# A change to a kernel

A Trainium2 kernel in raw Bass. Each change is traced through the code before it is run; then its result is given, and at the end why.

## The inputs

From the reference program:

~~~python
kernel_name = 'mk_perceiver_d4_seqx_r8_5ab344'
~~~

The reference program's inputs, by name, type and shape:

~~~text
x: float32 [1, 128, 512]
ctx_4096: float32 [1, 2048, 512]
mask_BxSxS2_ff0: float32 [1, 128, 2048]
mask_1x1xSxS2_ff0: float32 [1, 1, 128, 2048]
L0_xattn_Wq: float32 [512, 512]
L0_xattn_bq: float32 [512]
L0_xattn_Wk: float32 [512, 512]
L0_xattn_bk: float32 [512]
L0_attn_wq: float32 [512, 4096]
L0_attn_wk: float32 [512, 1024]
L0_attn_wv: float32 [512, 1024]
L0_attn_wo: float32 [4096, 512]
L0_ffn_lora_A: float32 [8, 16, 512]
L0_ffn_lora_B: float32 [8, 512, 16]
L0_ffn_W: float32 [512, 512]
L0_ffn_bias: float32 [512]
L0_ffn_lora_weights: float32 [8]
L1_xattn_Wq_w: float32 [512, 512]
L1_xattn_Wq_b: float32 [512]
L1_xattn_Wk_w: float32 [512, 512]
L1_xattn_Wk_b: float32 [512]
L1_xattn_fn_w: float32 [512]
L1_xattn_qn_w: float32 [512]
L1_xattn_kn_w: float32 [512]
L1_attn_in_proj_w: float32 [18560, 512]
L1_attn_conv_w: float32 [10240, 1, 4]
L1_attn_conv_b: float32 [10240]
L1_attn_dt_bias: float32 [128]
L1_attn_D: float32 [128]
L1_attn_norm_w: float32 [8192]
L1_attn_out_proj_w: float32 [512, 8192]
L1_ffn_W_base: float32 [512, 512]
L1_ffn_b_base: float32 [512]
L1_ffn_W_gate: float32 [8, 512]
L1_ffn_W_thr: float32 [512]
L1_ffn_b_thr: float32 [1]
L1_ffn_A_w: float32 [8, 16, 512]
L1_ffn_B_w: float32 [8, 512, 16]
L2_xattn_wq: float32 [512, 4096]
L2_xattn_wk: float32 [512, 1024]
L2_xattn_wv: float32 [512, 1024]
L2_xattn_wo: float32 [4096, 512]
L2_attn_wq: float32 [512, 512]
L2_attn_wk: float32 [128, 512]
L2_attn_wv: float32 [128, 512]
L2_attn_wo: float32 [512, 512]
L2_ffn_gate_w: float32 [8, 512]
L2_ffn_gate_b: float32 [8]
L2_ffn_expert_w: float32 [8, 512, 512]
L2_ffn_expert_b: float32 [8, 512]
L3_xattn_Wq: float32 [4096, 512]
L3_xattn_Wk: float32 [1024, 512]
L3_xattn_Wv: float32 [1024, 512]
L3_xattn_Wo: float32 [512, 4096]
L3_xattn_q_norm_w: float32 [128]
L3_xattn_k_norm_w: float32 [128]
L3_attn_weight_qkv: float32 [6144, 512]
L3_attn_weight_proj: float32 [512, 4096]
L3_ffn_W_base: float32 [512, 512]
L3_ffn_b_base: float32 [512]
L3_ffn_enc0: float32 [32, 512]
L3_ffn_enc1: float32 [8, 512]
L3_ffn_coefs0: float32 [3, 512, 32]
L3_ffn_coefs1: float32 [3, 512, 8]
L3_ffn_mask0: bool [3, 512, 32]
L3_ffn_mask1: bool [3, 512, 8]
~~~

## The kernel

This version passes the check below. Parts that the changes do not touch are left out, as marked.

~~~python
from contextlib import ExitStack
import numpy as np
import concourse.bass as bass
from concourse import mybir
F32 = mybir.dt.float32
U8 = mybir.dt.uint8
ACT = mybir.ActivationFunctionType
ALU = mybir.AluOpType
AX_X = mybir.AxisListType.X
P = 128
D = 512
DC = D // P
# ... lines 13 to 30 left out
    def filled(self, name, i=0):
        return self.prog.sem("filled_" + self.at[name][0]), self.value(name, i)
    def drained(self, name, i=0):
        return self.prog.sem("drained_" + self.at[name][0]), self.value(name, i) + 1
    def room(self, name, i=0):
        return self.prog.sem("drained_" + self.at[name][0]), self.value(name, i)
    def fill(self, name):
        return self.prog.sem("filled_" + self.at[name][0])
    def drain(self, name):
        return self.prog.sem("drained_" + self.at[name][0])
    def done(self, name, i=0):
        return self.prog.sem(self.at[name][0]), self.value(name, i)
    def mark(self, name):
        return self.prog.sem(self.at[name][0])
    def loaded(self, name, i=0):
        return self.prog.sem(self.at[name][0]), self.value(name, i) * 16
    def before(self, sem, i=0, kind=""):
# ... lines 48 to 73 left out
E8 = 8
# ... lines 75 to 90 left out
        self.bank = [ctx.enter_context(nc.psum_tensor(f"bank{b}", [P, 512], F32)) for b in range(4, 8)]
# ... lines 92 to 95 left out
        self.xnT = self.area("xnT").rearrange("p (o t) -> p o t", o=DC)
# ... lines 97 to 101 left out
        self.ahead = Ahead(self, "l2x", self.area("pack1", 1700, 4772))
# ... lines 103 to 106 left out
    def ps(self, b):
        return self.wide[:, 512 * b:512 * b + 512] if b < 4 else self.bank[b - 4][:, :]
# ... lines 109 to 112 left out
def heads(ap, h):
    return ap.rearrange("p (h n) -> p h n", h=h)
def per_head(ap, n):
    return ap.unsqueeze(2).broadcast_to([ap.shape[0], ap.shape[1], n])
# ... lines 117 to 122 stand in the diff
    def sp(self, sp):
# ... lines 124 to 155 left out
    def ln_pe(self, pe, ph):
        k = self.k
        pe.wait_ge(*ph.done("ln_xn"))
        pe.wait_ge(*ph.room("ln"))
        self.turn(pe, k.ps(4), k.xn, DC).then_inc(ph.fill("ln"), 1)
    def ln_act(self, act, ph):
# ... lines 162 to 178 stand in the diff
        for j, name in enumerate(names):
            pe.wait_ge(*ph.room(name))
            self.turn(pe, self.k.ps(int(ph.at[name][0])), probs[:, j * 512:(j + 1) * 512], 4).then_inc(ph.fill(name), 1)
class Ahead:
# ... lines 183 to 196 left out
    def load_second(self, eng):
        for j in range(3):
            kv = self.k.dram[self.source][4 + j][:, 2048:3072].rearrange("p (o n) -> p o n", o=DC)
            for part in range(2):
                eng.dma_start(self.second[part][:, :, j * P:(j + 1) * P], kv[:, 2 * part:2 * part + 2, P:2 * P]).then_inc(self.weights_sem(1), 16)
# ... lines 202 to 208 left out
    def load(self, eng, half):
        for j in range(4):
            kv = self.k.dram[self.source][4 * half + j][:, 2048:3072].rearrange("p (o n) -> p o n", o=DC)
            eng.dma_start(self.wv[:, :, j * P:(j + 1) * P], kv[:, :, P:2 * P]).then_inc(self.weights_sem(), 16)
    def pe(self, pe, u):
        k, (ph, event, i), t = self.k, self.home[u], u % KT
        n = self.groups(u) * P
        out = k.ps(int(ph.at[event][0]))[:, 0:n]
        pe.wait_ge(*context_loaded(k))
        if self.second and u >= KT:
            pe.wait_ge(self.weights_sem(1), 96)
        else:
            pe.wait_ge(self.weights_sem(), 64 * (1 + u // KT))
        pe.wait_ge(*ph.room(event, i))
        for o in range(DC):
            last = pe.matmul(out, k.ctxT[:, o, t * P:(t + 1) * P], self.weights(u // KT, o, n), start=o == 0, stop=o == DC - 1)
        last.then_inc(ph.fill(event), 1)
    def act(self, act, u):
        k, (ph, event, i), half, t = self.k, self.home[u], u // KT, u % KT
        act.wait_ge(*ph.filled(event, i))
        if u >= 2:
            act.wait_ge(self.stored_sem(u), 16 * (u // 2))
        n = self.groups(u)
        stage = self.stage[u % 2][:, 0:n * P]
        act.activation(stage, k.ps(int(ph.at[event][0]))[:, 0:n * P], ACT.Copy).then_inc(ph.drain(event), 1)
        act.wait_ge(*ph.drained(event, i))
        dst = self.out[4 * half:4 * half + n, :, t * P:(t + 1) * P].rearrange("g p n -> p g n")
        act.dma_start(dst, heads(stage, n)).then_inc(self.stored_sem(u), 16)
# ... lines 237 to 239 left out
class L0Xattn(Layer):
    TURNS = ["t0", "t1", "t2", "t3"]
    def __init__(self, k):
        super().__init__(k)
        self.y = self.p = Phase(k, [("load_wq", "load_pack0"), ("load_wk", "load_l0x_keys"), ("load_bias", "load_l0x_biases"), ("load_ctxT0", "load_ctxT0"), ("load_ctxT1", "load_ctxT1"), ("load_ctxT2", "load_ctxT2"), ("load_ctxT3", "load_ctxT"), ("load_ctx", "load_ctx")] + LN_EVENTS + [
            ("q_0", "5"), ("q_1", "6"), ("qT_0", "4"), ("qT_1", "7"), ("q2_0", "5"), ("q2_1", "6"), ("q2T_0", "4"), ("q2T_1", "7"),
            ("s", "0"), ("shift", "shift"), ("a0", "6"), ("a1", "5"), ("t0", "4"), ("t1", "5"), ("t2", "4"), ("t3", "5"), ("y", "7")])
        k.ahead.host(self.p, "a0", [0])
        k.ahead.host(self.p, "a1", [1])
# ... lines 249 to 252 left out
        self.q, self.qT, self.q2, self.q2T = w[:, 0:512], heads(w[:, 512:1024], DC), w[:, 1024:1536], heads(w[:, 1536:2048], DC)
# ... lines 254 to 257 left out
    def sp(self, sp):
# ... lines 259 to 262 left out
        for c in range(4):
            block = slice(512 * c, 512 * c + 512)
            sp.dma_start(k.ctxT[:, :, block], whole[:, :, block]).then_inc(self.p.mark(f"load_ctxT{c}"), 16)
        k.ahead.load(sp, 0)
        sp.dma_start(k.area("ctx"), k.dram["ctx"]).then_inc(self.p.mark("load_ctx"), 16)
# ... lines 268 to 276 left out
    def pe(self, pe):
# ... lines 278 to 280 left out
        pe.wait_ge(k.sem("load_const"), 16)
        self.ln_pe(pe, p)
        self.warm(pe, 0, 4)
        pe.wait_ge(*p.drained("ln"))
        pe.wait_ge(*p.loaded("load_wq"))
        for h in range(2):
            pe.wait_ge(*p.room(f"q_{h}"))
            self.quarter(pe, h, k.xnT, self.wq, (0, 1, 2, 3)).then_inc(p.fill(f"q_{h}"), 1)
        for h in range(2):
            self.turn_half(pe, h, "q", "qT", self.q)
        pe.wait_ge(*p.loaded("load_wk"))
        pe.wait_ge(*p.drained("qT_0"))
        for h in range(2):
            pe.wait_ge(*p.room(f"q2_{h}"))
            self.quarter(pe, h, self.qT, self.wk, (0, 1))
        pe.wait_ge(*p.drained("qT_1"))
        for h in range(2):
            self.quarter(pe, h, self.qT, self.wk, (2, 3)).then_inc(p.fill(f"q2_{h}"), 1)
# ... lines 299 to 301 left out
        for c in range(4):
            pe.wait_ge(*p.loaded(f"load_ctxT{c}"))
# ... lines 304 to 312 left out
        pe.wait_ge(*p.loaded("load_ctx"))
# ... lines 314 to 317 left out
            last = pe.matmul(k.ps(7), self.probsT[:, t, :], k.ctxN[:, t, :], start=t == 0, stop=t == KT - 1)
        last.then_inc(p.fill("y"), 1)
    def act(self, act):
        k, p = self.k, self.p
        self.ln_act(act, p)
        for name, out in (("qT", self.qT), ("q2T", self.q2T)):
            for h in range(2):
                act.wait_ge(*p.filled(f"{name}_{h}"))
                act.activation(out[:, 2 * h:2 * h + 2, :], heads(k.ps((4, 7)[h])[:, 0:256], 2), ACT.Copy).then_inc(p.drain(f"{name}_{h}"), 1)
        act.wait_ge(*p.done("shift"))
        act.activation(self.probs, k.wide[:, :], ACT.Exp, bias=self.b, scale=self.scale, accum_out=self.sum).then_inc(p.drain("s"), 1)
        k.ahead.act(act, 0)
        k.ahead.act(act, 1)
        for j in (1, 3):
            name = self.TURNS[j]
            act.wait_ge(*p.filled(name))
            act.activation(self.probsT[:, 4 * j:4 * j + 4, :], heads(k.ps(5), 4), ACT.Copy).then_inc(p.drain(name), 1)
        if "L1x" in k.layers:
            k.layers["L1x"].act_context(act)
    def dve(self, v):
        k, p = self.k, self.p
        self.ln_dve_late(v, p)
        v.wait_ge(*p.loaded("load_bias"))
        for h in range(2):
            half = slice(256 * h, 256 * h + 256)
            v.wait_ge(*p.filled(f"q_{h}"))
# ... lines 344 to 355 left out
        v.tensor_scalar(self.b, self.c, self.m, self.scale, ALU.subtract, ALU.mult).then_inc(p.mark("shift"), 1)
# ... lines 357 to 364 left out
        v.wait_ge(*p.drained("y"))
# ... lines 366 to 372 stand in the diff
        self.w, self.a = (pack[:, C_L0F[n]].rearrange("p (o n) -> p o n", o=DC) for n in ("w", "a"))
# ... lines 374 to 376 left out
    def sp(self, sp):
# ... lines 378 to 380 left out
        sp.dma_start(k.area("work", 3584, 3584 + C_L0F["all"]), k.dram["l0f"]).then_inc(self.p.mark("load_pack"), 16)
    def pe(self, pe):
# ... lines 383 to 392 stand in the diff
        self.turn(pe, k.ps(4), self.h, 1).then_inc(p.fill("hT"), 1)
        pe.wait_ge(*p.drained("hT"))
        pe.matmul(k.ps(7), self.hT, self.b, start=False, stop=True).then_inc(p.fill("y"), 1)
    def act(self, act):
        k, p = self.k, self.p
        k.ahead.act(act, 19)
        act.wait_ge(*p.filled("h"))
        act.activation(self.h, k.ps(5)[:, 0:P], ACT.Copy).then_inc(p.drain("h"), 1)
# ... lines 401 to 407 stand in the diff
# ... lines 408 to 413 left out
class SelfAttention(Layer):
    PROJECT = [("load_qkv", "load_qkv"), ("q", "0"), ("kv", "1"), ("v", "v_ready"), ("qT", "queries_turned"), ("kT", "keys_turned")]
    ATTEND = [("load_wo", "load_wo"), ("s", "2"), ("shift", "shift"), ("exp", "exp"), ("norm", "norm"),
# ... lines 417 to 431 left out
        self.wkv = self.wqkv[:, C_QKV["kv"]].rearrange("p (o n) -> p o n", o=DC)
# ... lines 433 to 435 left out
        self.qn, self.qT, self.tmp, self.probs, self.probsT, self.oT, kk = (nxt() for _ in range(7))
        self.tabs = k.area("pack1", 5000, 5000 + C_ROPE_Q["all"])
        self.cosT, self.sinT = k.area("pack1", 5200, 5328), k.area("pack1", 5328, 5456)
        self.kn, self.kT, self.v, self.tmpk = (kk[:, j * P:(j + 1) * P] for j in range(4))
# ... lines 440 to 444 left out
        src = k.dram["l0a"]
# ... lines 446 to 460 left out
    def pe_queries(self, pe, ph, g=0):
# ... lines 462 to 471 left out
    def pe_keys(self, pe, ph, g=0):
# ... lines 473 to 477 left out
        self.project(pe, k.ps(1)[:, P:2 * P], self.wkv[:, :, P:2 * P], P).then_inc(ph.fill("kv"), 1)
    def first_group(self, ph):
        return ph is self.first
    def pe_scores(self, pe, ph, g=0):
# ... lines 482 to 488 left out
    def pe_probs(self, pe, ph, g=0):
# ... lines 490 to 492 left out
    def pe_attend(self, pe, ph, g=0):
# ... lines 494 to 496 left out
        pe.matmul(self.k.ps(6), self.v, self.probsT, start=True, stop=True).then_inc(ph.fill("oT"), 1)
    def pe_out(self, pe, ph, g=0, stop=False):
# ... lines 499 to 504 left out
    def pe(self, pe):
        k = self.k
        k.ahead.pe(pe, 2)
        self.ln_pe(pe, self.first)
        pe.wait_ge(*self.first.loaded("load_rope"))
        pe.wait_ge(*self.first.room("tab"))
        self.turn(pe, k.ps(3), self.tabs, 1).then_inc(self.first.fill("tab"), 1)
        pe.wait_ge(*self.last.room("y"))
        pe.matmul(k.ps(7), k.zeros, k.xn, start=True, stop=False, skip_group_check=True)
        pe.wait_ge(*self.first.drained("ln"))
        self.pe_queries(pe, self.first)
        self.pe_keys(pe, self.first)
        k.ahead.pe(pe, 3)
        for g in range(GROUPS - 1):
            self.pe_scores(pe, self.body, g)
            if g < GROUPS - 2:
                k.ahead.pe(pe, 4 + 2 * g)
            self.pe_queries(pe, self.body, g)
            self.pe_probs(pe, self.body, g)
            self.pe_attend_and_keys(pe, self.body, g)
            k.ahead.pe(pe, 5 + 2 * g if g < GROUPS - 2 else 16)
            self.pe_out(pe, self.body, g).then_inc(self.body.mark("part"), 1)
        self.pe_scores(pe, self.last)
        k.ahead.pe(pe, 17)
        self.pe_probs(pe, self.last)
        k.ahead.pe(pe, 18)
        self.pe_attend(pe, self.last)
        self.pe_out(pe, self.last, stop=True).then_inc(self.last.fill("y"), 1)
# ... lines 533 to 535 left out
    def act_values(self, act, ph, g=0):
# ... lines 537 to 540 left out
    def act_exp(self, act, ph, g=0):
        act.wait_ge(*ph.done("shift", g))
        act.activation(self.probs, self.probs, ACT.Exp).then_inc(ph.mark("exp"), 1)
    def act_probs_T(self, act, ph, g=0):
        act.wait_ge(*ph.filled("pT", g))
        act.activation(self.probsT, self.k.ps(3), ACT.Copy).then_inc(ph.drain("pT"), 1)
    def act(self, act):
        k = self.k
        k.ahead.act(act, 2)
        self.ln_act(act, self.first)
        self.act_values(act, self.first)
        k.ahead.act(act, 3)
        for g in range(GROUPS - 1):
            self.act_exp(act, self.body, g)
            if g < GROUPS - 2:
                k.ahead.act(act, 4 + 2 * g)
            self.act_probs_T(act, self.body, g)
            self.act_values(act, self.body, g)
            k.ahead.act(act, 5 + 2 * g if g < GROUPS - 2 else 16)
            if g == GROUPS - 3:
                k.ahead.load(act, 1)
        self.act_exp(act, self.last)
        k.ahead.act(act, 17)
        self.act_probs_T(act, self.last)
        k.ahead.act(act, 18)
    def dve_rope(self, v, src, out, product, tmp, n, drain):
        low, high, both = slice(0, HALF), slice(HALF, P), slice(0, P)
# ... lines 568 to 575 left out
        bank, f = self.k.ps(3)[:, 0:P], self.first
# ... lines 577 to 582 left out
    def dve_queries(self, v, ph, g=0):
        v.wait_ge(*ph.filled("q", g))
        self.dve_rope(v, self.k.ps(0), self.qT, self.qn, self.tmp, PER_GROUP, (ph.drain("q"), ph.drained("q", g))).then_inc(ph.mark("qT"), 1)
    def dve_keys(self, v, ph, g=0):
        v.wait_ge(*ph.filled("kv", g))
        self.dve_rope(v, self.k.ps(1)[:, 0:P], self.kT, self.kn, self.tmpk, 1, (ph.drain("kv"), ph.drained("kv", g))).then_inc(ph.mark("kT"), 1)
    def dve_softmax_shift(self, v, ph, g=0):
# ... lines 590 to 597 left out
    def dve_softmax_norm(self, v, ph, g=0):
# ... lines 599 to 604 left out
    def dve_out_T(self, v, ph, g=0):
# ... lines 606 to 648 left out
        self.probs, self.q, self.qT, self.q2T = w[:, 0:2048], w[:, 2048:2560], w[:, 2560:3072], w[:, 3072:3584]
# ... lines 650 to 717 left out
                self.turn(pe, k.ps(6), self.q, DC).then_inc(p.fill("qT"), 1)
# ... lines 719 to 752 left out
        for name, bank, src in ((f"ra{c}", 4, self.rfk), (f"rb{c}", 5, self.rk)):
# ... lines 754 to 766 left out
    def act(self, act):
        k, p = self.k, self.p
        if "L0x" not in k.layers:
            self.act_context(act)
        for c in range(DC):
            act.wait_ge(*p.filled(f"wkn{c}"))
            act.activation(self.wkn[:, c, :], k.ps(c), ACT.Copy).then_inc(p.drain(f"wkn{c}"), 1)
        for i in range(DC):
            act.wait_ge(*p.filled(f"form{i}"))
            own, rest = slice(i * P, (i + 1) * P), slice((i + 1) * P, D)
            if i < DC - 1:
                act.activation(self.form[:, i, rest], k.ps(i)[:, rest], ACT.Copy, scale=2.0)
            act.activation(self.form[:, i, own], k.ps(i)[:, own], ACT.Copy).then_inc(p.drain(f"form{i}"), 1)
        self.ln_act(act, p)
        act.wait_ge(*p.filled("line"))
        act.activation(self.line, k.ps(5), ACT.Copy, scale=2.0).then_inc(p.drain("line"), 1)
        for c in range(DC):
            s = slice(512 * c, 512 * c + 512)
            act.wait_ge(*p.filled(f"ra{c}"))
            act.activation(self.row_a[:, s], k.ps(4), ACT.Copy).then_inc(p.drain(f"ra{c}"), 1)
            act.wait_ge(*p.filled(f"rb{c}"))
            act.activation(self.row_b[:, s], k.ps(5), ACT.Copy).then_inc(p.drain(f"rb{c}"), 1)
        act.wait_ge(*p.done("shift"))
        act.activation(self.probs, self.probs, ACT.Exp, bias=self.nb, scale=self.rqs, accum_out=self.sum).then_inc(p.mark("exp"), 1)
        k.ahead.act(act, 20)
        k.ahead.act(act, 21)
# ... lines 793 to 824 left out
                v.tensor_tensor(heads(self.qT, DC), heads(k.ps(6), DC), per_head(self.qk, P), ALU.mult).then_inc(p.drain("qT"), 1)
# ... lines 826 to 848 left out
        v.tensor_scalar(self.nb, self.m, self.rqs, -1.0, ALU.mult, ALU.mult).then_inc(p.mark("shift"), 1)
# ... lines 850 to 876 left out
    return k.sem("load_ctxT"), 16
def context_rows_loaded(k):
    return k.sem("load_ctx"), 16
# ... lines 880 to 906 left out
        self.wg = w[:, C_SCAN["gate"]].rearrange("p (o n) -> p o n", o=DC)
# ... lines 908 to 931 left out
        src = k.dram["l1a"]
# ... lines 933 to 974 left out
        def rstd(ph, g=0):
# ... lines 976 to 986 left out
        src = self.table[:, 8:24] if isinstance(group, int) else self.table[:, bass.ds(group * 56 + 8, 16)]
        pool.tensor_copy(self.decay_cs, src).then_inc(ph.mark("cs_g"), 1)
    def pe_channels(self, pe, ph, g=0):
# ... lines 990 to 998 left out
    def pe_gate(self, pe, ph, g=0, halves=(0, 1)):
# ... lines 1000 to 1005 left out
    def pe_rows(self, pe, ph, g=0):
# ... lines 1007 to 1013 left out
    def pe_cb(self, pe, ph, g=0):
# ... lines 1015 to 1017 left out
    def pe_mix(self, pe, ph, g=0):
# ... lines 1019 to 1026 left out
    def pe_turn(self, pe, ph, g=0):
# ... lines 1028 to 1032 left out
    def pe_out(self, pe, ph, g=0):
# ... lines 1034 to 1049 left out
        pe.matmul(k.ps(7), k.zeros, k.xn, start=True, stop=True).then_inc(f.mark("empty"), 1)
# ... lines 1051 to 1079 left out
    def act_channels(self, act, ph, g=0):
# ... lines 1081 to 1087 left out
    def act_tanh(self, act, ph, g=0):
        act.wait_ge(*ph.done("conv", g))
        act.activation(self.tanh, self.conv, ACT.Tanh, scale=0.5).then_inc(ph.mark("th"), 1)
    def act_gate(self, act, ph, g=0):
# ... lines 1092 to 1096 left out
    def act_fall(self, act, ph, g=0):
# ... lines 1098 to 1103 left out
    def act_decay(self, act, ph, g=0):
        act.wait_ge(*ph.done("fall", g))
        act.activation(self.decay, self.decay, ACT.Exp, scale=-1.0).then_inc(ph.mark("decay"), 1)
    def act_square(self, act, ph, g=0):
# ... lines 1108 to 1137 left out
    def dve_taps(self, v, ph, name, g=0, between=None):
# ... lines 1139 to 1154 left out
    def dve_conv_first(self, v, ph, g=0, group=0):
# ... lines 1156 to 1159 left out
    def dve_conv_last(self, v, ph, g=0, between=None):
        self.dve_taps(v, ph, "x1", g, between).then_inc(ph.mark("conv"), 1)
    def dve_silu(self, v, ph, g=0):
# ... lines 1163 to 1167 left out
    def dve_gate(self, v, ph, g=0):
# ... lines 1169 to 1173 left out
    def dve_table(self, v, ph, g=0, group=0):
        n = 56
        src = self.table[:, (GROUPS - 1) * n:] if isinstance(group, int) else self.table[:, bass.ds(group * n, n)]
        v.wait_ge(*ph.before("4", g, "drained_"))
        self.k.link(v.tensor_copy(self.table_g, src))
    def dve_rows(self, v, ph, g=0):
# ... lines 1180 to 1191 left out
    def dve_gated(self, v, ph, g=0):
# ... lines 1193 to 1202 left out
    def dve_norm_var(self, v, ph, g=0):
        v.wait_ge(*ph.done("ssq", g))
        v.tensor_scalar(self.ssq, self.ssq, 1.0 / GROUP_D, 4e-5, ALU.mult, ALU.add).then_inc(ph.mark("yvar"), 1)
    def dve_add_part(self, v, ph, g=0):
# ... lines 1207 to 1210 left out
    def dve_out_T(self, v, ph, g=0):
# ... lines 1212 to 1268 left out
        v.wait_ge(*self.last.drained("y"))
# ... lines 1270 to 1276 stand in the diff
        pack_ = k.area("pack0")
        self.w, self.a, self.wg = (pack_[:, C_L1F[n]].rearrange("p (o n) -> p o n", o=DC) for n in ("w", "a", "gate"))
# ... lines 1279 to 1284 left out
    def sp(self, sp):
# ... lines 1286 to 1288 left out
        sp.dma_start(k.area("pack0", 0, C_L1F["all"]), k.dram["l1f"]).then_inc(self.p.mark("load_pack"), 16)
    def pe(self, pe):
# ... lines 1291 to 1307 stand in the diff
        k, p = self.k, self.p
        k.ahead.act(act, 29)
# ... lines 1310 to 1322 stand in the diff
        v.wait_ge(*p.drained("g"))
        v.tensor_scalar(self.g[:, 8:9], self.g[:, 8:9], self.bthr, None, ALU.add)
        k.link(v.reduce_max(self.m, self.g[:, 0:8], AX_X))
        v.tensor_scalar(self.e, self.g[:, 0:8], self.m, None, ALU.subtract).then_inc(p.mark("shift"), 1)
        v.wait_ge(*p.done("exp"))
# ... lines 1328 to 1339 left out
        v.tensor_tensor(heads(self.h, E8), heads(k.ps(5)[:, 0:P], E8), per_head(self.w8, 16), ALU.mult).then_inc(p.drain("h"), 1)
# ... lines 1341 to 1344 left out
class CrossAttention(Layer):
    BLOCKS = range(KT // 4)
    SCORE_BANKS, KEY_BANK, OUT_BANK = 4, 0, 4
    def phases(self):
# ... lines 1349 to 1355 left out
        project = [("load_q", "load_q"), ("q", "6"), ("load_k", "load_k")] + [(f"k{b}", str(b)) for b in self.BLOCKS]
# ... lines 1357 to 1365 left out
    def __init__(self, k, source, rope):
# ... lines 1367 to 1371 left out
        wkv = w[:, 2048:3072].rearrange("p (o n) -> p o n", o=DC)
# ... lines 1373 to 1376 left out
        self.qn, self.qT, self.tmp = a[:, 8192:8704], a[:, 8704:9216], a[:, 9216:9728]
# ... lines 1378 to 1386 left out
    def load(self, sp, part, g):
        src = self.k.dram[self.source]
        row = src[g] if isinstance(g, int) else src[bass.ds(g, 1), :, :].rearrange("a p n -> p (a n)")
        if part in ("k", "v"):
            kv = row[:, 2048:3072].rearrange("p (o n) -> p o n", o=DC)
# ... lines 1392 to 1431 left out
        def norms(ph, g=0, before_queries=KT // 4):
# ... lines 1433 to 1443 left out
    def shift(self, eng, b):
        block = self.probsT[:, 2048 * b:2048 * b + 2048].rearrange("p (t n) -> p t n", t=4)
        return eng.tensor_tensor(block, block, every_head(self.mrow, 4), ALU.subtract)
    def pe_block_scores(self, pe, ph, b, g=0):
# ... lines 1448 to 1450 left out
    def pe_block_values(self, pe, ph, b, g=0):
# ... lines 1452 to 1455 left out
    def pe_scores(self, pe, ph, g=0):
# ... lines 1457 to 1464 left out
    def pe_max(self, pe, ph, name, g=0):
# ... lines 1466 to 1475 left out
    def pe_queries(self, pe, ph, g=0):
# ... lines 1477 to 1479 left out
    def pe_project(self, pe, ph, g=0):
# ... lines 1481 to 1488 left out
    def pe_keys(self, pe, ph, b, g=0):
        pe.wait_ge(*ph.room(f"k{b}", g))
        self.four_tiles(pe, self.k.ps(self.KEY_BANK + b), self.wk, b).then_inc(ph.fill(f"k{b}"), 1)
    def pe_keys_T(self, pe, ph, b, g=0):
        pe.wait_ge(*ph.room(f"kT{b}", g))
        self.turn(pe, self.k.ps(self.KEY_BANK + b), self.keys[:, 512 * b:512 * b + 512], 4).then_inc(ph.fill(f"kT{b}"), 1)
    def pe_queries_T(self, pe, ph, g=0):
        pe.wait_ge(*ph.room("qT", g))
        self.turn(pe, self.k.ps(6), self.qn, PER_GROUP).then_inc(ph.fill("qT"), 1)
    def pe_attend(self, pe, ph, g=0, between=None):
# ... lines 1499 to 1514 left out
    def pe_heads_T(self, pe, ph, g=0):
# ... lines 1516 to 1520 left out
    def pe_out(self, pe, ph, g=0, stop=False):
# ... lines 1522 to 1536 left out
        pe.matmul(k.ps(7), k.zeros, k.xn, start=True, stop=False, skip_group_check=True)
# ... lines 1538 to 1567 left out
    def act_values(self, act, ph, g=0):
# ... lines 1569 to 1571 left out
    def act_exp(self, act, ph, b, g=0):
# ... lines 1573 to 1575 left out
    def act_squares(self, act, ph, b, g=0):
# ... lines 1577 to 1620 left out
    def act(self, act):
        act.wait_ge(*self.first.loaded("load_tab"))
        if not self.rope:
            act.wait_ge(*self.first.done("ones"))
        self.act_first(act, self.first)
        with act.Fori(0, GROUPS - 1) as g:
            self.act_values(act, self.body, g)
            self.act_project(act, self.body, g)
            self.act_heads_T(act, self.body, g)
        self.act_values(act, self.last)
        for b in self.BLOCKS:
            self.act_exp(act, self.last, b)
        self.act_heads_T(act, self.last)
# ... lines 1634 to 1746 left out
class CrossAhead(CrossAttention):
# ... lines 1748 to 1756 left out
    def phases(self):
# ... lines 1758 to 1763 left out
        project = [("load_q", "load_q"), ("q", "6"), ("load_k", "load_k")] + [(f"k{b}", str(2 + b)) for b in self.BLOCKS]
# ... lines 1765 to 2086 left out
        def fill(j):
            if self.rope:
                k.ahead3.pe(pe, 14 + j)
            elif j == 3:
                k.layers["L3f"].pe_basis(pe, self.last)
            else:
                self.pe_block_values(pe, self.last, min(j, 3))
# ... lines 2094 to 2193 left out
    def dve(self, v):
# ... lines 2195 to 2237 left out
        decoders = {9: lambda: k.layers["L3f"].dve_decoders(v)} if not self.rope and "L3f" in k.layers else None
# ... lines 2239 to 2246 left out
class L2Attn(Layer):
    STEPS = 2 * PER_GROUP
# ... lines 2249 to 2255 stand in the diff
        self.y = self.p = Phase(k, units + ev + [("oT", "6"), ("oT_last", "4"), ("y", "7")])
# ... lines 2257 to 2259 left out
        self.wq, self.wkv = (pack_[:, C_L2A[n]].rearrange("p (o n) -> p o n", o=DC) for n in ("wq", "wkv"))
# ... lines 2261 to 2270 left out
    def sp(self, sp):
# ... lines 2272 to 2275 left out
        sp.dma_start(k.area("pack1", 0, C_L2A["wkv"].stop), src[:, 0:C_L2A["wkv"].stop]).then_inc(p.mark("load_pack"), 16)
# ... lines 2277 to 2281 left out
    def pe(self, pe):
# ... lines 2283 to 2292 stand in the diff
        pe.wait_ge(*p.room("kT"))
        self.turn(pe, k.ps(3), self.kn, 1).then_inc(p.fill("kT"), 1)
        k.ahead3.pe(pe, 20)
        pe.wait_ge(*p.drained("q"))
        pe.wait_ge(*p.room("qT"))
        self.turn(pe, k.ps(4), self.by_head, PER_GROUP).then_inc(p.fill("qT"), 1)
        def scores(i):
            pe.wait_ge(*p.room(f"s{i}"))
            pe.matmul(k.ps(i % 2), self.qT[:, (i // 2) * P:(i // 2 + 1) * P], self.spread_keys[:, (i % 2) * 512:(i % 2 + 1) * 512],
# ... lines 2302 to 2315 left out
        pe.wait_ge(*p.drained("kT"))
# ... lines 2317 to 2341 left out
        output((3,)).then_inc(p.fill("y"), 1)
# ... lines 2343 to 2349 stand in the diff
        for i in range(self.STEPS + 1):
            if i < self.STEPS:
                act.wait_ge(*p.done(f"shift{i}"))
                act.activation(self.probs[i % 2], self.probs[i % 2], ACT.Exp).then_inc(p.mark(f"exp{i}"), 1)
            if i >= 1:
                act.wait_ge(*p.filled(f"pT{i - 1}"))
                act.activation(self.pT[(i - 1) % 2], k.ps(2 + (i - 1) % 2), ACT.Copy).then_inc(p.drain(f"pT{i - 1}"), 1)
            if i == self.STEPS - 1:
                act.wait_ge(*p.filled("oT"))
                act.activation(self.oT[:, 0:3 * P], k.ps(6)[:, 0:3 * P], ACT.Copy).then_inc(p.drain("oT"), 1)
            if i + 1 < self.STEPS:
                k.ahead3.act(act, 21 + i)
        act.wait_ge(*p.filled("oT_last"))
        act.activation(self.oT[:, 3 * P:4 * P], k.ps(4)[:, 3 * P:4 * P], ACT.Copy).then_inc(p.drain("oT_last"), 1)
# ... lines 2364 to 2369 left out
        self.k.link(v.tensor_tensor(both(out)[:, :, 1, :], both(src)[:, :, 1, :], cos, ALU.mult))
    def dve(self, v):
        k, p = self.k, self.p
        self.ln_dve(v, p)
        k.link(v.reduce_sum(self.own, heads(k.ident, GROUPS), AX_X))
        k.link(v.memset(self.spread_values, 0.0))
        v.wait_ge(*p.loaded("load_tab"))
        v.wait_ge(*p.filled("kv"))
# ... lines 2378 to 2383 left out
        v.tensor_tensor(self.kn, self.kn, self.tmpk, ALU.add).then_inc(p.drain("kv"), 1)
# ... lines 2385 to 2389 left out
        v.wait_ge(*p.filled("kT"))
        v.tensor_tensor(heads(self.spread_keys, GROUPS), every_head(k.ps(3)[:, 0:P], GROUPS), per_head(self.own, P), ALU.mult).then_inc(p.drain("kT"), 1)
        def shift(i):
# ... lines 2393 to 2398 left out
            v.tensor_tensor(pr, pr, per_head(self.max, P), ALU.subtract).then_inc(p.mark(f"shift{i}"), 1)
        def norm(i):
            pr = heads(self.probs[i % 2], 4)
            v.wait_ge(*p.done(f"exp{i}"))
# ... lines 2403 to 2405 left out
        for i in range(self.STEPS + 1):
            if i >= 1:
                norm(i - 1)
            if i < self.STEPS:
                shift(i)
        v.wait_ge(*p.filled("y"))
        self.add_output(v, p)
class L2Ffn(Layer):
    SLOTS = 8
# ... lines 2415 to 2421 stand in the diff
        pack_ = k.area("pack0")
        self.wg = pack_[:, C_L2F["gate"]].rearrange("p (o n) -> p o n", o=DC)
        self.bg, self.rank = pack_[:, C_L2F["bgate"]], pack_[:, C_L2F["rank"]]
        self.bias, self.selT = k.area("work", 0, 512)[0:E8, :], k.area("work", 512, 640)[0:E8, :]
# ... lines 2426 to 2428 left out
        self.g, self.e, self.sel = s[:, 0:8], s[:, 8:16], s[:, 16:24]
# ... lines 2430 to 2433 left out
    def sp(self, sp):
# ... lines 2435 to 2438 left out
        sp.dma_start(k.area("pack0", 0, C_L2F["all"]), k.dram["l2f_gate"]).then_inc(self.p.mark("load_pack"), 16)
# ... lines 2440 to 2445 left out
        sp.dma_start(self.bias, k.dram["l2f_bias"]).then_inc(self.p.mark("load_bias"), 16)
        for j in range(self.SLOTS, E8):
            sp.wait_ge(*self.p.filled(f"e{j - self.SLOTS}"))
            self.load_expert(sp, j)
    def pe(self, pe):
# ... lines 2451 to 2460 stand in the diff
            self.project(pe, k.ps(j % 4), self.slots[j % self.SLOTS], D).then_inc(p.fill(f"e{j}"), 1)
            if j == 3:
                pe.wait_ge(*p.done("sel"))
                pe.wait_ge(*p.room("selT"))
                pe.transpose(k.ps(5)[0:E8, 0:P], self.sel, k.ident).then_inc(p.fill("selT"), 1)
        pe.wait_ge(*p.drained("selT"))
        pe.wait_ge(*p.loaded("load_bias"))
        pe.wait_ge(*p.room("y"))
        pe.matmul(k.ps(7), self.selT, self.bias, start=True, stop=True).then_inc(p.fill("y"), 1)
# ... lines 2470 to 2476 stand in the diff
        act.activation(self.selT, k.ps(5)[0:E8, 0:P], ACT.Copy).then_inc(p.drain("selT"), 1)
    def dve(self, v):
        k, p = self.k, self.p
        self.ln_dve(v, p)
        v.wait_ge(*p.loaded("load_pack"))
        v.wait_ge(*p.filled("g"))
        v.tensor_tensor(self.g, k.ps(6)[:, 0:E8], self.bg, ALU.add).then_inc(p.drain("g"), 1)
        v.wait_ge(*p.drained("g"))
        k.link(v.reduce_max(self.m, self.g, AX_X))
        v.tensor_scalar(self.e, self.g, self.m, None, ALU.subtract).then_inc(p.mark("shift"), 1)
        v.wait_ge(*p.done("exp"))
# ... lines 2488 to 2493 left out
        v.tensor_scalar(self.sel, self.e, self.top, None, ALU.is_equal).then_inc(p.mark("sel"), 1)
        v.wait_ge(*p.done("sel"))
        for j in range(E8):
            v.wait_ge(*p.filled(f"e{j}"))
            v.scalar_tensor_tensor(out=k.x, in0=k.ps(j % 4), scalar=self.sel[:, j:j + 1], in1=k.x, op0=ALU.mult,
# ... lines 2499 to 2502 left out
class L3Attn(Layer):
    def __init__(self, k):
        super().__init__(k)
        self.y = self.p = Phase(k, [("load_v", "load_values")] + LN_EVENTS + [("v0", "5"), ("v1", "6"), ("y", "7")])
        self.wv = k.area("weights", 5120, 9216).rearrange("p (o n) -> p o n", o=DC)
        self.rows, self.pair = k.area("weights", 9216, 11264), k.area("weights", 11264, 12288)
        self.sums = k.area("pack0", 0, 4096)
        self.vT = k.area("work", 4096, 5120)
    def load_early(self, sp):
        sp.dma_start(self.k.area("weights", 5120, 9216), self.k.dram["l3a_v"]).then_inc(self.p.mark("load_v"), 16)
# ... lines 2513 to 2520 left out
    def pe(self, pe):
        k, p = self.k, self.p
        pe.wait_ge(*p.room("v0"))
        self.warm(pe, 5, 9)
        self.ln_pe(pe, p)
        self.warm(pe, 5, 2)
        pe.wait_ge(*p.drained("ln"))
        pe.wait_ge(*p.loaded("load_v"))
        for j in range(2):
            pe.wait_ge(*p.room(f"v{j}"))
            for c in range(4):
                g = 4 * j + c
                for o in range(DC):
                    last = pe.matmul(k.ps(5 + j)[:, c * P:(c + 1) * P], self.wv[:, o, g * P:(g + 1) * P], k.xnT[:, o, :], start=o == 0, stop=o == DC - 1)
            last.then_inc(p.fill(f"v{j}"), 1)
        pe.wait_ge(*k.layers["L3x"].last.done("row_sum"))
        pe.wait_ge(*p.room("y"))
        for g in range(GROUPS):
            if g % 4 == 0:
                pe.wait_ge(*p.drained(f"v{g // 4}"))
            last = pe.matmul(k.ps(7), self.vT[:, g * P:(g + 1) * P], self.sums[:, g * 512:(g + 1) * 512], start=g == 0, stop=g == GROUPS - 1)
        last.then_inc(p.fill("y"), 1)
    def act(self, act):
        k, p = self.k, self.p
        self.ln_act(act, p)
        for j in range(2):
            act.wait_ge(*p.filled(f"v{j}"))
            act.activation(self.vT[:, 512 * j:512 * j + 512], k.ps(5 + j), ACT.Copy).then_inc(p.drain(f"v{j}"), 1)
    def dve(self, v):
        k, p = self.k, self.p
        self.ln_dve_late(v, p)
        v.wait_ge(*p.filled("y"))
        self.add_scaled_output(v, p)
class L3Ffn(Layer):
    def __init__(self, k):
        super().__init__(k)
        self.y = self.p = Phase(k, [("load_pack", "load_pack1"), ("load_mask", "load_fmask"), ("load_coef", "load_coef"), ("load_f", "load_fourier"), ("w", "decoders")] + LN_EVENTS + [
            ("e", "5"), ("e_out", "encoded"), ("eT", "4"), ("y", "7")])
        pack_ = k.area("pack1")
        self.w, self.enc = (pack_[:, C_L3F[n]].rearrange("p (o n) -> p o n", o=DC) for n in ("w", "enc"))
# ... lines 2561 to 2566 left out
    def sp(self, sp):
# ... lines 2568 to 2571 left out
        sp.dma_start(k.area("pack1", 0, C_L3F["all"]), k.dram["l3f"]).then_inc(self.p.mark("load_pack"), 16)
    def load_early(self, sp, queries_done):
        k = self.k
        sp.dma_start(self.mask_words, k.dram["l3f_mask"]).then_inc(self.p.mark("load_mask"), 16)
        sp.dma_start(self.coef, k.dram["l3f"][:, C_L3F["coef"]]).then_inc(self.p.mark("load_coef"), 16)
        sp.wait_ge(*queries_done)
        sp.dma_start(k.area("weights", 0, 2048), k.dram["fourier"]).then_inc(self.p.mark("load_f"), 16)
    def pe_basis(self, pe, ph):
        k, p = self.k, self.p
        pe.wait_ge(*p.done("w"))
        pe.wait_ge(*p.loaded("load_f"))
# ... lines 2583 to 2587 left out
    def act_basis(self, act, ph):
        act.wait_ge(*ph.filled("m"))
        act.activation(self.m, self.k.ps(5)[0:R3, :], ACT.Copy, scale=0.5).then_inc(ph.drain("m"), 1)
    def pe(self, pe):
        k, p = self.k, self.p
        pe.wait_ge(*p.room("e"))
        self.warm(pe, 5, 9)
        self.ln_pe(pe, p)
        self.warm(pe, 5, 2)
        pe.wait_ge(*p.drained("ln"))
        pe.wait_ge(*p.room("e"))
        pe.wait_ge(*p.loaded("load_pack"))
        self.project(pe, k.ps(5), self.enc, R3).then_inc(p.fill("e"), 1)
        pe.wait_ge(*p.room("y"))
        self.project(pe, k.ps(7), self.w, D, stop=False)
        pe.wait_ge(*p.drained("e"))
        pe.transpose(k.ps(4)[0:R3, 0:P], self.e, k.ident).then_inc(p.fill("eT"), 1)
        pe.wait_ge(*p.drained("eT"))
        pe.wait_ge(*k.layers["L3x"].last.drained("m"))
        pe.matmul(k.ps(7), self.eT, self.m, start=False, stop=True).then_inc(p.fill("y"), 1)
    def act(self, act):
        k, p = self.k, self.p
        self.ln_act(act, p)
        act.wait_ge(*p.filled("e"))
        act.activation(self.e, k.ps(5)[:, 0:R3], ACT.Copy).then_inc(p.drain("e"), 1)
        act.wait_ge(*p.filled("eT"))
        act.activation(self.eT, k.ps(4)[0:R3, 0:P], ACT.Copy).then_inc(p.drain("eT"), 1)
    def dve_decoders(self, v):
        k, p = self.k, self.p
        v.wait_ge(*p.loaded("load_mask"))
        v.wait_ge(*p.loaded("load_coef"))
# ... lines 2619 to 2623 left out
        v.tensor_tensor(dec, dec, masked[:, :, 2, :], ALU.add).then_inc(p.mark("w"), 1)
    def dve(self, v):
        k, p = self.k, self.p
        self.ln_dve_late(v, p)
        v.wait_ge(*p.loaded("load_pack"))
        k.link(v.tensor_tensor(k.x, k.x, self.bias, ALU.add))
        v.wait_ge(*p.filled("y"))
        self.add_scaled_output(v, p)
LAYERS = ("L0x", "L0a", "L0f", "L1x", "L1a", "L1f", "L2x", "L2a", "L2f", "L3x", "L3a", "L3f")
def build(nc, dram, out):
    with ExitStack() as ctx:
        k = Program(nc, ctx, dram)
        start = Phase(k, [("load_const", "load_const"), ("load_x", "load_x"), ("zeros", "zeros"), ("store", "store")])
# ... lines 2637 to 2694 left out
def group_weights(wq, wk, wv, wo, d=P):
    out = []
    for g in range(GROUPS):
        q = tiles(wq[:, g * 512:(g + 1) * 512])
        kv = tiles(np.concatenate([wk[:, g * P:(g + 1) * P], wv[:, g * P:(g + 1) * P]], axis=1))
# ... lines 2700 to 2772 left out
def kernel(**inputs):
# ... lines 2774 to 2777 left out
    dram = {n[3:]: nc.dram_tensor(n, a.shape, mybir.dt.from_np(a.dtype), kind="ExternalInput").ap() for n, a in arrays.items()}
    dram["cs"] = nc.dram_tensor("scan_cs", (GROUPS, HG * P), F32).ap()
# ... lines 2780 to 2783 left out
~~~

## The check

Each version is built for the chip and then run in the instruction-level simulator with its race detector on. The run must end, and the outputs must be finite and agree with the reference within bounds. A version can fail by a data race, a semaphore race, a deadlock, NaN or inf, wrong values, a read of memory that it has not written, or a refusal by the build. The simulator fills memory that was never written with NaN and refuses most reads of bytes that still belong to an earlier tile.

## Change 1, to the kernel above

~~~diff
--- before.py
+++ after.py
@@ -117,6 +117,7 @@
 def every_head(ap, h):
     return ap.unsqueeze(1).broadcast_to([ap.shape[0], h, ap.shape[1]])
 LN_EVENTS = [("ln_var", "ln_var"), ("ln_rstd", "ln_rstd"), ("ln_xn", "ln_xn"), ("ln", "4")]
+LN_EVENTS_TWO = LN_EVENTS + [("ln_half", "ln_half")]
 class Layer:
     def __init__(self, k):
         self.k = k
@@ -162,17 +163,25 @@
         k = self.k
         act.wait_ge(*ph.filled("ln"))
         act.activation(k.xnT, heads(k.ps(4), DC), ACT.Copy).then_inc(ph.drain("ln"), 1)
-    def ln_dve_copy(self, v, ph):
+    def ln_act_halves(self, act, ph):
+        k = self.k
+        act.wait_ge(*ph.filled("ln"))
+        act.activation(k.xnT[:, 0:2, :], heads(k.ps(4)[:, 0:256], 2), ACT.Copy).then_inc(ph.mark("ln_half"), 1)
+        act.activation(k.xnT[:, 2:4, :], heads(k.ps(4)[:, 256:512], 2), ACT.Copy).then_inc(ph.drain("ln"), 1)
+    def ln_dve_halves(self, v, ph):
         k = self.k
         v.wait_ge(*ph.filled("ln"))
-        v.tensor_copy(k.xnT, heads(k.ps(4), DC)).then_inc(ph.drain("ln"), 1)
+        v.tensor_copy(k.xnT[:, 0:2, :], heads(k.ps(4)[:, 0:256], 2)).then_inc(ph.mark("ln_half"), 1)
+        v.tensor_copy(k.xnT[:, 2:4, :], heads(k.ps(4)[:, 256:512], 2)).then_inc(ph.drain("ln"), 1)
     def turn(self, pe, out, src, n):
         for j in range(n):
             last = pe.transpose(out[:, j * P:(j + 1) * P], src[:, j * P:(j + 1) * P], self.k.ident)
         return last
-    def project(self, pe, out, w, n, start=True, stop=True, src=None):
+    def project(self, pe, out, w, n, start=True, stop=True, src=None, halves=None):
         src = self.k.xnT if src is None else src
         for o in range(DC):
+            if halves and o == 2:
+                pe.wait_ge(*halves.drained("ln"))
             last = pe.matmul(out[:, 0:n], src[:, o, :], w[:, o, :], start=start and o == 0, stop=stop and o == DC - 1)
         return last
     def softmax_turn_pe(self, pe, ph, probs, names):
@@ -366,7 +375,7 @@
 class L0Ffn(Layer):
     def __init__(self, k):
         super().__init__(k)
-        self.y = self.p = Phase(k, [("load_pack", "load_pack1")] + LN_EVENTS + [
+        self.y = self.p = Phase(k, [("load_pack", "load_pack1")] + LN_EVENTS_TWO + [
             ("h", "5"), ("hT", "4"), ("y", "7"), ("a", "6")])
         k.ahead.host(self.p, "a", [19])
         pack = k.area("work", 3584)
@@ -383,10 +392,10 @@
         k, p = self.k, self.p
         k.ahead.pe(pe, 19)
         self.ln_pe(pe, p)
-        pe.wait_ge(*p.drained("ln"))
+        pe.wait_ge(*p.done("ln_half"))
         pe.wait_ge(*p.loaded("load_pack"))
         pe.wait_ge(*p.room("h"))
-        self.project(pe, k.ps(5), self.a, P).then_inc(p.fill("h"), 1)
+        self.project(pe, k.ps(5), self.a, P, halves=p).then_inc(p.fill("h"), 1)
         pe.wait_ge(*p.room("y"))
         self.project(pe, k.ps(7), self.w, D, stop=False)
         pe.wait_ge(*p.drained("h"))
@@ -401,7 +410,7 @@
     def dve(self, v):
         k, p = self.k, self.p
         self.ln_dve_late(v, p)
-        self.ln_dve_copy(v, p)
+        self.ln_dve_halves(v, p)
         v.wait_ge(*p.loaded("load_pack"))
         k.link(v.tensor_scalar(self.coef2, self.coef, 2.0, None, ALU.mult))
         if "L1x" in k.layers:
@@ -1270,7 +1279,7 @@
 class L1Ffn(Layer):
     def __init__(self, k):
         super().__init__(k)
-        self.y = self.p = Phase(k, [("load_pack", "load_pack0")] + LN_EVENTS + [
+        self.y = self.p = Phase(k, [("load_pack", "load_pack0")] + LN_EVENTS_TWO + [
             ("g", "6"), ("h", "5"), ("shift", "shift"), ("thr", "threshold_exp"), ("exp", "exp"), ("hw", "hidden"), ("hT", "4"), ("y", "7"), ("a0", "0"), ("a1", "1")])
         k.ahead.host(self.p, "a0", [29])
         k.ahead.host(self.p, "a1", [30])
@@ -1291,17 +1300,17 @@
         k, p = self.k, self.p
         k.ahead.pe(pe, 29)
         self.ln_pe(pe, p)
-        pe.wait_ge(*p.drained("ln"))
+        pe.wait_ge(*p.done("ln_half"))
         pe.wait_ge(*p.loaded("load_pack"))
         pe.wait_ge(*p.room("g"))
-        self.project(pe, k.ps(6), self.wg, E8 + 1).then_inc(p.fill("g"), 1)
+        self.project(pe, k.ps(6), self.wg, E8 + 1, halves=p).then_inc(p.fill("g"), 1)
         pe.wait_ge(*p.room("h"))
         self.project(pe, k.ps(5), self.a, P).then_inc(p.fill("h"), 1)
         pe.wait_ge(*p.room("y"))
         self.project(pe, k.ps(7), self.w, D, stop=False)
-        k.ahead.pe(pe, 30)
         pe.wait_ge(*p.drained("h"))
         self.turn(pe, k.ps(4), self.h, 1).then_inc(p.fill("hT"), 1)
+        k.ahead.pe(pe, 30)
         pe.wait_ge(*p.drained("hT"))
         pe.matmul(k.ps(7), self.hT, self.b, start=False, stop=True).then_inc(p.fill("y"), 1)
     def act(self, act):
@@ -1310,13 +1319,13 @@
         act.wait_ge(*p.done("shift"))
         act.activation(self.te, self.g[:, 8:9], ACT.Exp, scale=-1.0)
         act.activation(self.e, self.e, ACT.Exp, accum_out=self.sum).then_inc(p.mark("exp"), 1)
-        k.ahead.act(act, 30)
         act.wait_ge(*p.filled("hT"))
         act.activation(self.hT, k.ps(4)[:, 0:P], ACT.Copy).then_inc(p.drain("hT"), 1)
+        k.ahead.act(act, 30)
     def dve(self, v):
         k, p = self.k, self.p
         self.ln_dve(v, p)
-        self.ln_dve_copy(v, p)
+        self.ln_dve_halves(v, p)
         v.wait_ge(*p.loaded("load_pack"))
         v.wait_ge(*p.filled("g"))
         v.tensor_copy(self.g, k.ps(6)[:, 0:9]).then_inc(p.drain("g"), 1)
@@ -2249,7 +2258,7 @@
     def __init__(self, k):
         super().__init__(k)
         ev = [("load_pack", "load_pack1"), ("load_tab", "load_l2a_rope")] + [(f"load_wo{g}", "load_l2a_out") for g in range(GROUPS)]
-        ev += LN_EVENTS + [("kv", "1"), ("q", "0"), ("v", "v_ready"), ("kT", "3"), ("qT", "4")]
+        ev += LN_EVENTS_TWO + [("kv", "1"), ("q", "0"), ("v", "v_ready"), ("kT", "3"), ("qT", "4")]
         for i in range(self.STEPS):
             ev += [(f"s{i}", "01"[i % 2]), (f"shift{i}", "shift"), (f"exp{i}", "exp"), (f"norm{i}", "norm"), (f"pT{i}", "23"[i % 2])]
         units = [(f"a{j}", "5") for j in range(GROUPS + 1)]
@@ -2283,10 +2292,10 @@
         k, p = self.k, self.p
         k.ahead3.pe(pe, 19)
         self.ln_pe(pe, p)
-        pe.wait_ge(*p.drained("ln"))
+        pe.wait_ge(*p.done("ln_half"))
         pe.wait_ge(*p.loaded("load_pack"))
         pe.wait_ge(*p.room("kv"))
-        self.project(pe, k.ps(1), self.wkv, 256).then_inc(p.fill("kv"), 1)
+        self.project(pe, k.ps(1), self.wkv, 256, halves=p).then_inc(p.fill("kv"), 1)
         pe.wait_ge(*p.room("q"))
         self.project(pe, k.ps(0), self.wq, D).then_inc(p.fill("q"), 1)
         pe.wait_ge(*p.drained("kv"))
@@ -2343,7 +2352,7 @@
     def act(self, act):
         k, p = self.k, self.p
         k.ahead3.act(act, 19)
-        self.ln_act(act, p)
+        self.ln_act_halves(act, p)
         act.wait_ge(*p.filled("qT"))
         act.activation(self.qT, k.ps(4), ACT.Copy).then_inc(p.drain("qT"), 1)
         k.ahead3.act(act, 20)
@@ -2415,7 +2424,7 @@
     def __init__(self, k):
         super().__init__(k)
         ev = [("load_pack", "load_pack0"), ("load_bias", "load_bias")] + [(f"load{j}", f"load_expert{j % self.SLOTS}") for j in range(E8)]
-        ev += LN_EVENTS + [("g", "6"), ("shift", "shift"), ("exp", "exp"), ("sel", "chosen"), ("selT", "5")]
+        ev += LN_EVENTS_TWO + [("g", "6"), ("shift", "shift"), ("exp", "exp"), ("sel", "chosen"), ("selT", "5")]
         ev += [(f"e{j}", str(j % 4)) for j in range(E8)] + [("y", "7")]
         self.y = self.p = Phase(k, [("a", "5")] + ev)
         k.ahead3.host(self.p, "a", [28])
@@ -2451,10 +2460,10 @@
         k, p = self.k, self.p
         k.ahead3.pe(pe, 28)
         self.ln_pe(pe, p)
-        pe.wait_ge(*p.drained("ln"))
+        pe.wait_ge(*p.done("ln_half"))
         pe.wait_ge(*p.loaded("load_pack"))
         pe.wait_ge(*p.room("g"))
-        self.project(pe, k.ps(6), self.wg, E8).then_inc(p.fill("g"), 1)
+        self.project(pe, k.ps(6), self.wg, E8, halves=p).then_inc(p.fill("g"), 1)
         for j in range(E8):
             pe.wait_ge(*p.loaded(f"load{j}"))
             pe.wait_ge(*p.room(f"e{j}"))
@@ -2470,7 +2479,7 @@
     def act(self, act):
         k, p = self.k, self.p
         k.ahead3.act(act, 28)
-        self.ln_act(act, p)
+        self.ln_act_halves(act, p)
         act.wait_ge(*p.done("shift"))
         act.activation(self.e, self.e, ACT.Exp, accum_out=self.sum).then_inc(p.mark("exp"), 1)
         act.wait_ge(*p.filled("selT"))
~~~

### Trace

1. The diff in order.
 - `LN_EVENTS_TWO` adds the event `("ln_half", "ln_half")`, a new semaphore name.
 - `ln_act_halves` and `ln_dve_halves` split the bank 4 to `xnT` copy: columns 0:256 increment `ln_half`, columns 256:512 increment `drained_4`. `ln_dve_copy` goes away.
 - `project` gains `halves`, a wait on `drained("ln")` before `o == 2`.
 - L0Ffn: new events, PE waits on `ln_half`, the bank 5 projection takes `halves=p`, DVE uses the halves.
 - L1Ffn: the same with bank 6. Unit 30 (bank 1) moves after the `hT` turn on PE and after the `hT` copy on ACT.
 - L2Attn: bank 1 projection, ACT halves.
 - L2Ffn: bank 6 projection, ACT halves.

2. Shapes. `k.xnT` is `[128, 4, 128]`, so `xnT[:, 0:2, :]` is `[128, 2, 128]`. `heads(k.ps(4)[:, 0:256], 2)` is also `[128, 2, 128]`. The second pair is `xnT[:, 2:4, :]` and columns 256:512. Transposed block j sits at columns 128j, so blocks 0,1 go to `o` 0,1 and blocks 2,3 to `o` 2,3. Together all 512 columns are covered once. DVE and ACT may both read PSUM as F32 and write SBUF. `act` in L0x already uses the same form with `heads(k.ps(...)[:, 0:256], 2)`.

3. Does the first half reach PE before it is read? PE waits `p.done("ln_half")`, whose increment is attached to the first copy itself. Matmuls `o = 0, 1` read `src[:, 0, :]` and `src[:, 1, :]` only. At `o == 2`, `pe.wait_ge(*halves.drained("ln"))` stands before the matmul reading `src[:, 2, :]`. The second copy carries `ph.drain("ln")`. Reads and writes that overlap in time are in disjoint bytes.

4. PSUM banks during the overlap. While the second copy reads bank 4, PE writes bank 5 (L0f), 6 (L1f), 1 (L2a), 6 (L2f). The Trainium skill's page on PSUM makes a collision a matter of one bank and quadrant, so these differ. Can PE write bank 4 again too soon? In L0f `self.turn(pe, k.ps(4), self.h, 1)` has no room wait. It follows the first `project`, in which PE waited both `ln_half` and `drained("ln")`. Both readers of bank 4 are complete by then. L2a and L1f have the same order, with `room("qT")` besides in L2a.

5. Can a later `project` read unfinished `xnT`? L0f `self.w`, L1f `self.a` and `self.w`, and L2a `self.wq` are all issued after the first `project` on PE, which holds both waits. They need no `halves`. The lines between L2a's `kv` turn and the scores are printed in part; any PE read of `xnT` there also follows those waits.

6. Can `xnT` be overwritten while the previous layer's matmuls read it? Both copies follow `wait_ge(*ph.filled("ln"))`. The increment is on the last transpose, and the Trainium skill's page on TensorE says matmuls complete in program order. Earlier `xnT` readers on PE are therefore done.

7. Semaphore counts. Each of the four phases increments `ln_half` exactly once: L0f and L1f by DVE, L2a and L2f by ACT. `mark` adds 1 and `done` waits for the phase's count. By the counting that `loaded` shows (`value * 16`), these are 1, 2, 3, 4. Could an increment of a later phase satisfy an earlier wait? Phase n+1's increment needs `filled("ln")` of phase n+1, which PE issues after passing phase n's `ln_half` wait. So no. Every listed `ln_half` event has a producer: L0f and L1f `dve` call `ln_dve_halves`, and L2a and L2f `act` call `ln_act_halves`. `drained_4` still gets one increment for `ln` per phase, so the other bank 4 counts stay as they were. The body of `Phase` is left out.

8. Who copied in L0f and L1f before? `ln_dve_copy`, so replacing it with the DVE form adds no second writer. In L2a and L2f `self.ln_act` is replaced. Neither layer shows a further `ln` copy; parts of L2a's `dve` are left out, but the `ln` drain there belonged to ACT before.

9. A wait in the middle of an accumulation group: `start` is still only at `o == 0`, `stop` at `o == 3`, and no other PE instruction comes between. The bits of the bank stay set for `o = 2, 3`.

10. L1f, the moved unit 30. PE: `drained("h")`, turn into bank 4 with `fill("hT")`, unit 30 into bank 1 with `fill("a1")`, `drained("hT")`, final matmul. ACT: exp, `filled("hT")`, copy with `drain("hT")`, then `filled("a1")`, copy, `drained("a1")`, DMA. Does either side wait in a cycle? ACT needs `hT` first and PE gives it first. PE's unit 30 waits for `room("a1", i)`, context, weights; none needs ACT's `hT` copy or later work of this layer. `drained("h")` comes from DVE after exp, which ACT issues before waiting on `hT`. No cycle. Had only one side moved, PE and ACT would still have met, but here both are in the same order.

11. Unit 30's buffers. It reads `ctxT` and the second-half weights and writes bank 1; ACT copies to `stage[0]` after waiting `stored_sem(30)` at `16 * 15 = 240`. Unit 28, the earlier user of `stage[0]`, is thereby stored. ACT reads bank 4 for `hT` while PE writes bank 1; different banks. Unit 29 used bank 0. ACT's copies of 29 and 30 remain in order on one queue.

12. Could another engine take `filled("hT")` of L1f as a sign that unit 30 is finished? L1f `y` still follows unit 30's matmuls on PE. The SP lines of L2x are left out. With `KT` 16, as four 512-column context blocks imply, unit 31 is not hosted in L1f, so `ctxT` and the weights have to outlive this layer. The stored counter still has to be reached by its total before the readers of `out` start.

13. `if halves and o == 2` uses the phase object as a truth value; the class body is left out, and nothing printed gives it a length. Callers without `halves` keep their behaviour. One new semaphore name is added; the named ones that can be counted in the printed events stay short of the 256 on the core, of which some are reserved.

14. Weighing. The riskiest new access is matmul `o = 2` reading `xnT` while the second copy writes it, closed by `pe.wait_ge(*halves.drained("ln"))`. The bank 4 reuse for `hT` is closed by the same wait together with `ln_half`. The reorder of unit 30 is symmetric on PE and ACT. What stays open is only unseen SP waits. A pass is expected.

Verdict before the run: it passes the check (chance of passing: 89 in 100).

### Result

The version passed the check.

## Why change 1 passed

A near version failed with a data race:

~~~text
PsumBankConflict: PSUM bank conflict (core 0): Activation READ(bank4) and the earlier DVE READ(bank4) both use PSUM bank 0, partitions 0-31, and nothing orders them: the earlier instruction is DVE instruction #14 and engine Activation is only synchronized with DVE instructions through #12.
Prior Instruction I-5516 : DVE TensorCopy wait:S[filled_4]>=1 out=[dt.float32@mem_set+51968:[[53008, 128], [1, 256]]] in=[dt.float32@bank4_set:[[512, 128], [1, 256]]]  update:S[drained_4]++1
[cut]
~~~

From that version to this one (the hunks that bear on the fault; 15 others are left out):

~~~diff
--- before.py
+++ after.py
@@ -164,19 +164,23 @@
         act.wait_ge(*ph.filled("ln"))
         act.activation(k.xnT, heads(k.ps(4), DC), ACT.Copy).then_inc(ph.drain("ln"), 1)
-    def ln_act_rest(self, act, ph):
+    def ln_act_halves(self, act, ph):
         k = self.k
         act.wait_ge(*ph.filled("ln"))
-        act.activation(k.xnT[:, 2:4, :], heads(k.ps(4)[:, 256:512], 2), ACT.Copy).then_inc(ph.mark("ln_rest"), 1)
-    def ln_dve_half(self, v, ph):
+        act.activation(k.xnT[:, 0:2, :], heads(k.ps(4)[:, 0:256], 2), ACT.Copy).then_inc(ph.mark("ln_half"), 1)
+        act.activation(k.xnT[:, 2:4, :], heads(k.ps(4)[:, 256:512], 2), ACT.Copy).then_inc(ph.drain("ln"), 1)
+    def ln_dve_halves(self, v, ph):
         k = self.k
         v.wait_ge(*ph.filled("ln"))
-        v.tensor_copy(k.xnT[:, 0:2, :], heads(k.ps(4)[:, 0:256], 2)).then_inc(ph.drain("ln"), 1)
+        v.tensor_copy(k.xnT[:, 0:2, :], heads(k.ps(4)[:, 0:256], 2)).then_inc(ph.mark("ln_half"), 1)
+        v.tensor_copy(k.xnT[:, 2:4, :], heads(k.ps(4)[:, 256:512], 2)).then_inc(ph.drain("ln"), 1)
     def turn(self, pe, out, src, n):
         for j in range(n):
             last = pe.transpose(out[:, j * P:(j + 1) * P], src[:, j * P:(j + 1) * P], self.k.ident)
         return last
-    def project(self, pe, out, w, n, start=True, stop=True, src=None):
+    def project(self, pe, out, w, n, start=True, stop=True, src=None, halves=None):
         src = self.k.xnT if src is None else src
         for o in range(DC):
+            if halves and o == 2:
+                pe.wait_ge(*halves.drained("ln"))
             last = pe.matmul(out[:, 0:n], src[:, o, :], w[:, o, :], start=start and o == 0, stop=stop and o == DC - 1)
         return last
@@ -326,5 +329,5 @@
     def act(self, act):
         k, p = self.k, self.p
-        self.ln_act_rest(act, p)
+        self.ln_act(act, p)
         for name, out in (("qT", self.qT), ("q2T", self.q2T)):
             for h in range(2):
@@ -344,5 +347,4 @@
         k, p = self.k, self.p
         self.ln_dve_late(v, p)
-        self.ln_dve_half(v, p)
         v.wait_ge(*p.loaded("load_bias"))
         for h in range(2):
@@ -405,5 +406,4 @@
         k, p = self.k, self.p
         k.ahead.act(act, 19)
-        self.ln_act_rest(act, p)
         act.wait_ge(*p.filled("h"))
         act.activation(self.h, k.ps(5)[:, 0:P], ACT.Copy).then_inc(p.drain("h"), 1)
@@ -411,5 +411,5 @@
         k, p = self.k, self.p
         self.ln_dve_late(v, p)
-        self.ln_dve_half(v, p)
+        self.ln_dve_halves(v, p)
         v.wait_ge(*p.loaded("load_pack"))
         k.link(v.tensor_scalar(self.coef2, self.coef, 2.0, None, ALU.mult))
@@ -1318,5 +1317,4 @@
         k, p = self.k, self.p
         k.ahead.act(act, 29)
-        self.ln_act_rest(act, p)
         act.wait_ge(*p.done("shift"))
         act.activation(self.te, self.g[:, 8:9], ACT.Exp, scale=-1.0)
@@ -1328,5 +1326,5 @@
         k, p = self.k, self.p
         self.ln_dve(v, p)
-        self.ln_dve_half(v, p)
+        self.ln_dve_halves(v, p)
         v.wait_ge(*p.loaded("load_pack"))
         v.wait_ge(*p.filled("g"))
@@ -2356,5 +2353,5 @@
         k, p = self.k, self.p
         k.ahead3.act(act, 19)
-        self.ln_act_rest(act, p)
+        self.ln_act_halves(act, p)
         act.wait_ge(*p.filled("qT"))
         act.activation(self.qT, k.ps(4), ACT.Copy).then_inc(p.drain("qT"), 1)
@@ -2384,5 +2381,4 @@
         k, p = self.k, self.p
         self.ln_dve(v, p)
-        self.ln_dve_half(v, p)
         k.link(v.reduce_sum(self.own, heads(k.ident, GROUPS), AX_X))
         k.link(v.memset(self.spread_values, 0.0))
@@ -2485,5 +2480,5 @@
         k, p = self.k, self.p
         k.ahead3.act(act, 28)
-        self.ln_act_rest(act, p)
+        self.ln_act_halves(act, p)
         act.wait_ge(*p.done("shift"))
         act.activation(self.e, self.e, ACT.Exp, accum_out=self.sum).then_inc(p.mark("exp"), 1)
@@ -2493,5 +2488,4 @@
         k, p = self.k, self.p
         self.ln_dve(v, p)
-        self.ln_dve_half(v, p)
         v.wait_ge(*p.loaded("load_pack"))
         v.wait_ge(*p.filled("g"))
~~~

The easiest place to break was bank 4. Splitting its copy into `xnT` invites giving one half to each engine, and the near version did: `ln_dve_half` read columns 0:256 on DVE and `ln_act_rest` read columns 256:512 on Activation. Both waited only on `filled("ln")`, so neither waited on the other. The message names an Activation READ and a DVE TensorCopy of 256 columns, waiting `filled_4>=1` and updating `drained_4`, with Activation synchronized with DVE only through #12 while the copy is #14. That first count makes the first `ln`, in L0Xattn, the likely place; the Activation instruction itself is cut.

The deciding rule is in the message, which calls it a PSUM bank conflict, and in the Trainium skill's page on PSUM: two engines in one bank and quadrant collide, reads against reads and disjoint columns included.

Here both halves of a phase stay on one engine. `ln_dve_halves` serves L0Ffn and L1Ffn, `ln_act_halves` serves L2Attn and L2Ffn, and L0Xattn keeps `self.ln_act(act, p)`. Disjoint columns would not have been enough. The overlap that remains is PE with one copier, in different banks, and `pe.wait_ge(*halves.drained("ln"))` stands before `o == 2` reads the second half and before PE writes bank 4 again. The chip was not run.

The trace in hindsight. The forecast was right. Steps 3 and 4 decided it: the two waits guard `xnT` and the reuse of bank 4. The gap lies in the copiers. Step 4 compared bank 4 only with PE's writes, and step 8 asked for a second writer; neither asked whether two engines read bank 4 at once, which is what broke the near version. Step 8's facts, one copier per phase, do close it. Step 7 rested on the left-out body of `Phase`, step 11 on the left-out `stored_sem` (its 16 × 15 = 240 recounts correctly), step 12 on an inferred `KT` and unseen SP waits, and step 13 on a semaphore total never counted. The pass settles these for the build and the simulator only.

To carry over. When one copy out of a PSUM bank is split in two, check which engine issues each half: two engines on one bank and quadrant need an ordering between them even for reads of disjoint columns, and the consumer needs a wait for the second half.
